# Two linear-attention blocks and a quantised feed-forward over 256-token tiles

A Trainium2 kernel in raw Bass, and a series of changes to it. Each change is traced through the code, then its result is given.

The kernel processes 32 tiles of 256 tokens, each as two chunks of 128. Every compute engine walks the same step list through `walk`: `PREPARE` and `FIRST`, then a hardware loop over `BODY`, then `LAST` and `FINISH`, and each engine performs only the steps for which it has a function. Each step outside `NO_BANK` owns one unit, and unit u lives in bank u % 8. PE fills a bank and raises `full`, and the last reader raises `empty`, which `take` and `done` wait on. Named semaphores such as `x3_ready`, `b_ready` and `table_loaded` order SBUF buffers between PE, VectorE, ScalarE, GpSimd and the SP queue that loads inputs and stores results.

## The inputs

The reference program's inputs, by name, type and shape:

~~~text
L0_attn_a_x: float32 [4, 2048, 512]
L0_attn_a_Wq: float32 [512, 1024]
L0_attn_a_Wk: float32 [512, 1024]
L0_attn_a_Wv: float32 [512, 1024]
L0_attn_a_Wo: float32 [1024, 512]
L0_attn_a_bo: float32 [512]
L0_attn_b_q_w: float32 [512, 512]
L0_attn_b_k_w: float32 [512, 512]
L0_attn_b_v_w: float32 [512, 512]
L0_attn_b_Wq: float32 [16, 16, 32]
L0_attn_b_Wk: float32 [16, 16, 32]
L0_attn_b_g_w: float32 [256, 512]
L0_attn_b_g_b: float32 [256]
L0_attn_b_base_decay_logits: float32 [16, 16]
L0_attn_b_out_w: float32 [512, 512]
L0_attn_b_out_b: float32 [512]
L0_attn_b_ln_g: float32 [512]
L0_attn_b_ln_b: float32 [512]
L0_ffn_rhs: float32 [512, 512]
~~~

## The kernel

This version passes the check below. Parts that the changes do not touch are left out, as marked.

~~~python
from contextlib import ExitStack
import numpy as np
import concourse.bass as bass
from concourse import mybir
F32 = mybir.dt.float32
F16 = mybir.dt.float16
BF16 = mybir.dt.bfloat16
U32 = mybir.dt.uint32
ALU = mybir.AluOpType
ACT = mybir.ActivationFunctionType
AX_X = mybir.AxisListType.X
ABSMAX = bass.bass_isa.ReduceOp.absmax
P = 128
BATCH, SEQ, D = 4, 2048, 512
KD = D // P
T = 256
C = T // P
TILES = BATCH * SEQ // T
PER_SEQ = SEQ // T
HA, DA = 16, 64
PAIRS = HA // 2
VA = DA + 1
GROUPS = [(0, 1, 2), (3, 4, 5), (6, 7)]
INNER_A = HA * DA
KA = INNER_A // P
EPS_A = 0.001
HB, DB, R = 16, 32, 16
BB = HB * DB // P
HPB = HB // BB
MID = 64
LN_EPS = 1e-5
INT8_MAX = 127.0
MAGIC = 1.5 * 2.0 ** 23
PREPARE = ([("norm_a", c) for c in range(C)] + [("xT_a", c) for c in range(C)]
           + [("v_a", c, g) for c in range(C) for g in range(2)])
FINISH = [(n, 1, c) for c in range(C) for n in ("norm_f", "qT_f", "mm_f")]
BODY = [("norm_f", 1, 0), ("qk_a", 0), ("qk_a", 1), ("qk_a", 2), ("norm_f", 1, 1), ("qk_a", 3), ("qk_a", 4),
        ("qT_f", 1, 0), ("qk_a", 5), ("mm_f", 1, 0), ("bias_a", 0), ("qT_f", 1, 1), ("qk_a", 6), ("mm_f", 1, 1),
        ("bias_a", 1), ("kt_a", 0, 0), ("s_a", 0, 0, 0), ("s_a", 0, 0, 1), ("qk_a", 7),
        ("kt_a", 0, 1), ("s_a", 0, 1, 0), ("s_a", 0, 1, 1),
        ("o_a", 0, 0), ("s_a", 0, 2, 0), ("s_a", 0, 2, 1), ("u_a", 0, 0), ("o_a", 0, 1), ("u_a", 0, 1),
        ("o_a", 0, 2), ("u_a", 0, 2),
        ("kt_a", 1, 0), ("s_a", 1, 0, 0), ("s_a", 1, 0, 1), ("kt_a", 1, 1), ("aT_a", 0, 0), ("aT_a", 0, 1),
        ("s_a", 1, 1, 0), ("s_a", 1, 1, 1), ("norm_a", 0), ("o_a", 1, 0), ("wo_a", 0), ("norm_f", 0, 0),
        ("s_a", 1, 2, 0), ("s_a", 1, 2, 1), ("xT_a", 0), ("u_a", 1, 0), ("o_a", 1, 1), ("u_a", 1, 1),
        ("norm_a", 1), ("qT_f", 0, 0), ("o_a", 1, 2), ("mm_f", 0, 0), ("u_a", 1, 2), ("keep_a",),
        ("aT_a", 1, 0), ("v_a", 0, 0), ("aT_a", 1, 1), ("norm_b", 0), ("wo_a", 1), ("xT_b", 0), ("xT_a", 1),
        ("norm_f", 0, 1), ("v_a", 0, 1), ("v_b", 0), ("g_b", 0), ("v_a", 1, 0), ("qT_f", 0, 1), ("v_a", 1, 1),
        ("mm_f", 0, 1), ("norm_b", 1),
        ("q_b", 0), ("q_b", 1), ("k_b", 0), ("k_b", 1), ("xT_b", 1),
        ("q2_b", 0), ("q2_b", 1), ("k2_b", 0), ("qr_b", 0), ("k2_b", 1), ("qr_b", 1), ("g_b", 1), ("kr_b", 0),
        ("v_b", 1), ("kT_b", 0), ("kr_b", 1), ("s_b", 0, 0), ("s_b", 0, 1), ("s_b", 0, 2), ("s_b", 0, 3),
        ("kT_b", 1), ("y_b", 0, 0), ("y_b", 0, 1), ("u_b", 0), ("s_b", 1, 0), ("s_b", 1, 1), ("out_b", 0), ("s_b", 1, 2), ("s_b", 1, 3), ("norm_o", 0),
        ("y_b", 1, 0), ("y_b", 1, 1), ("u_b", 1), ("out_b", 1), ("norm_o", 1)]
FIRST = [s for s in BODY if s not in FINISH]
LAST = [s for s in BODY if s not in PREPARE]
NO_BANK = ("norm_a", "norm_f", "norm_b", "norm_o", "keep_a", "bias_a", "q2_b", "k2_b")
BANKS = 8
SETUP_UNITS = 25
def units(order):
    return [s for s in order if s[0] not in NO_BANK]
USES = len(units(BODY)) // BANKS
assert len(units(BODY)) % BANKS == 0
LEAD = [(PREPARE, -1, SETUP_UNITS), (FIRST, 0, SETUP_UNITS + len(units(PREPARE)))]
LOOP_UNITS = LEAD[1][2] + len(units(FIRST))
TAIL = [(LAST, TILES - 1, LOOP_UNITS + (TILES - 2) * len(units(BODY)))]
TAIL.append((FINISH, TILES, TAIL[0][2] + len(units(LAST))))
def hybrid_kernel(nc, x, Wq, Wk, Wv, Wo, bo, q_w, k_w, v_w, Wqr, Wkr, g_w, g_b, logits, out_w, out_b, ln_g, ln_b,
                  rhs, tables, out):
    ctx = ExitStack()
    with ctx:
        def sb(name, shape, dt=F32):
            return ctx.enter_context(nc.sbuf_tensor(name, shape, dt))
        def sem(name):
            return ctx.enter_context(nc.semaphore(name))
# ... lines 76 to 85 left out
        SQ, SK, SV, SO, SBQ, SBK, SBV, SBG = range(8)
# ... lines 87 to 132 left out
        def part(at, *shape):
            n = int(np.prod(shape))
            names = "abcd"[:len(shape)]
            return region[:, at:at + n].rearrange(f"p ({' '.join(names)}) -> p {' '.join(names)}",
                                                  **dict(zip(names, shape)))
        def halves(at, *shape):
            n = int(np.prod(shape)) // 2
            return region[:, at:at + n].bitcast(F16).rearrange("p (k t) -> p k t", k=shape[0])
# ... lines 141 to 166 left out
        ps = [ctx.enter_context(nc.psum_tensor(f"bank{i}", [P, 512], F32)) for i in range(BANKS)]
# ... lines 168 to 217 left out
        def after_setup(eng):
            for n in ready:
                eng.wait_ge(ready[n], 1)
        class Tile:
# ... lines 222 to 235 left out
                    self.dmas, self.next_dmas, self.tiles = t * 16 + 16, t * 16 + 32, t + 1
                self.prev, self.chunk, self.next = v[0:C], v[C:2 * C], v[2 * C:3 * C]
                self.first = not looped and t <= 0
                self.final = not looped and t == TILES
            def take(self, *step):
                u = self.taken[self.unit[step] % BANKS] = self.unit[step]
                if u >= BANKS:
                    self.eng.wait_ge(empty[u % BANKS], self.use[u // BANKS])
                return ps[u % BANKS], full[u % BANKS]
            def bank(self, *step):
                u = self.unit[step]
                return ps[u % BANKS], full[u % BANKS]
            def read(self, *step):
                u = self.unit[step]
                self.eng.wait_ge(full[u % BANKS], self.use[u // BANKS + 1])
                return ps[u % BANKS], empty[u % BANKS]
            def done(self, *step):
                u = self.unit[step]
                if self.taken.get(u % BANKS, u) > u:
                    return
                self.eng.wait_ge(empty[u % BANKS], self.use[u // BANKS + 1])
        def run(eng, steps_of):
            def walk(t, order):
                steps = steps_of(t)
                for name, *at in order:
                    if name in steps:
                        steps[name](*at)
            for order, t, base in LEAD:
                walk(Tile(eng, order, t, base), order)
            with eng.Fori(1, TILES - 1) as it:
                walk(Tile(eng, BODY, it, LOOP_UNITS, True), BODY)
            for order, t, base in TAIL:
                walk(Tile(eng, order, t, base), order)
        NAT = [("q", Wq, SQ), ("k", Wk, SK), ("v", Wv, SV), ("o", Wo, SO)]
        TRN = [("bq", q_w, SBQ), ("bk", k_w, SBK), ("bv", v_w, SBV), ("g", g_w, SBG), ("out", out_w, None)]
        parts = {"q": wa["q"], "k": wa["k"], "v": wa["v"], "o": wo, "bq": wb["q"], "bk": wb["k"], "bv": wb["v"],
                 "g": wg}
        TASKS = NAT + TRN + [("rhs", rhs, None)]
        block = ctx.enter_context(nc.Block())
        @block.sync
        def _(sp):
            for row, src in ((bo_row, bo), (outb_row, out_b), (lng_row, ln_g), (lnb_row, ln_b), (gb_row, g_b)):
                sp.dma_start(row[:, :], src.rearrange("(a n) -> a n", a=1).to_broadcast([P, src.shape[0]]))\
                    .then_inc(s_row, 16)
            sp.wait_ge(s_zero, 2)
            for hl in range(HPB):
                for dst, src in ((0, Wqr), (2, Wkr)):
# ... lines 283 to 286 left out
                                 logits.rearrange("(b l) r -> l r b", l=HPB)[hl]).then_inc(s_logit, 16)
            for n, (name, src, _) in enumerate(TASKS):
                if n >= 2:
                    sp.wait_ge(s_read, n - 1)
                rows = src.shape[0] // P
                sp.dma_start(stage[n % 2][:, 0:rows * src.shape[1]].rearrange("p (k n) -> p k n", k=rows),
                             src.rearrange("(k p) n -> p k n", p=P)).then_inc(s_load[n % 2], 16)
            for c in range(C):
                sp.dma_start(ffn[:, c, :], ln_b.rearrange("(a n) -> a n", a=1).to_broadcast([P, D]))\
                    .then_inc(out_free[c], 16)
            def load_x(t):
                sp.dma_start(xin[:, :, :], x[t].rearrange("(c p) d -> p c d", p=P)).then_inc(x_loaded, 16)
            def load_table(t):
                sp.dma_start(table[:, :], tables[t]).then_inc(table_loaded, 16)
            def store(t, counts):
                for c in range(C):
                    sp.wait_ge(out_ready, counts[c])
                    sp.dma_start(out[t][c * P:(c + 1) * P, :], ffn[:, c, :]).then_inc(out_free[c], 16)
            def next_loads(t, counts, after):
                sp.wait_ge(xhat["a"], counts[1])
                sp.wait_ge(xbias, counts[1])
                load_x(t)
                sp.wait_ge(x3_ready, counts[1])
                sp.wait_ge(b_ready, after)
                load_table(t)
            sp.wait_ge(kdec_used, 1)
            load_x(0)
            load_table(0)
            next_loads(1, [c + 1 for c in range(C)], C + 1)
            with sp.Fori(1, TILES - 1) as it:
                prev = [sp.snap(it * C + (c + 1 - C)) for c in range(C)]
                counts = [sp.snap(it * C + (c + 1)) for c in range(C)]
                after = sp.snap(it * C + (C + 1))
                store(it - 1, prev)
                next_loads(it + 1, counts, after)
            for t in (TILES - 2, TILES - 1):
                store(t, [C * t + c + 1 for c in range(C)])
            for c in range(C):
                sp.wait_ge(out_free[c], 16 * (TILES + 1))
        @block.gpsimd
        def _(pool):
            pool.memset(scores[:, :, :], 0.0).then_inc(s_zero, 1)
            pool.memset(logit[:, :], 0.0).then_inc(s_zero, 1)
            pool.memset(ident[:, :], 0.0).then_inc(s_pool, 1)
            pool.memset(causal[:, :], 1.0).then_inc(s_pool, 1)
            pool.memset(blocks[:, :], 0.0).then_inc(s_pool, 1)
            pool.memset(zero[:, :], 0.0)
            pool.memset(half[:, :], -0.5)
            pool.memset(eps[:, :], LN_EPS)
            for g in range(2):
                pool.memset(state_a[:, g * PAIRS // 2:(g + 1) * PAIRS // 2, :], 0.0).then_inc(kept_a, 1)
            pool.memset(state_b[:, :, :], 0.0).then_inc(b_ready, 1)
            pool.wait_ge(s_pool, 3)
            pool.affine_select(out=ident[:, :], in_=ident[:, :], compare_op=ALU.not_equal, fill=1.0, base=0,
# ... lines 341 to 359 left out
            def steps_of(t):
                def inverse_std(n, c, counts):
                    pool.wait_ge(mv[n], counts[c])
                    pool.tensor_tensor(var_eps[:, c:c + 1], mean_var[:, c, 1:2], eps[:, :], ALU.add)\
                        .then_inc(ve[n], 1)
                    pool.wait_ge(ve[n], counts[c])
                    pool.tensor_tensor(rstd[:, c:c + 1], var_eps[:, c:c + 1], half[:, :], ALU.pow)\
                        .then_inc(rs[n], 1)
                def norm_a(c):
                    inverse_std("a", c, t.next)
                def bias_a(c):
                    if not t.first:
                        pool.wait_ge(out_ready, t.prev[c])
                    pool.wait_ge(x_loaded, t.dmas)
                    pool.tensor_tensor(xw[:, c, :], xin[:, c, :], bo_row[:, :], ALU.add).then_inc(xbias, 1)
                def keep_a():
                    t.done("u_a", 1, 2)
                    pool.wait_ge(table_loaded, t.dmas)
                    for g in range(2):
                        h = slice(g * PAIRS // 2, (g + 1) * PAIRS // 2)
                        pool.tensor_tensor(state_a[:, h, :], state_a[:, h, :],
                                           keep[:, :, None].to_broadcast([P, PAIRS // 2, 2 * VA]), ALU.mult)\
                            .then_inc(kept_a, 1)
                def norm_f(w, c):
                    inverse_std(f"f{w}", c, t.prev if w else t.chunk)
                def mm_f(w, c):
                    t.done("mm_f", w, c)
                    if w == 0:
                        pool.tensor_tensor(xw[:, c, :], xw[:, c, :], xh[:, c, :], ALU.add).then_inc(x2_ready, 1)
                    else:
                        pool.wait_ge(x3_ready, t.prev[c])
                        pool.tensor_tensor(ffn[:, c, :], xw[:, c, :], ffn[:, c, :], ALU.add).then_inc(out_ready, 1)
                def norm_b(c):
                    inverse_std("b", c, t.chunk)
                def xT_b(c):
                    t.read("xT_b", c)
                    pool.tensor_tensor(xh[:, c, :], xh[:, c, :], outb_row[:, :], ALU.add).then_inc(xh_bias, 1)
                def g_b(c):
                    pool.wait_ge(gate_ready, t.chunk[c])
                    pool.tensor_tensor(gate[:, c, :], gate[:, c, :], k_decay[:, :], ALU.mult)\
                        .then_inc(gate_k_ready, 1)
                def qr_b(i):
                    if i == 1:
                        t.read("qr_b", 1)
                        for c in range(C):
                            z = zero[:, :, None].to_broadcast([P, HB, DB - R])
                            pool.tensor_tensor(khat[:, c, :, R:DB], z, z, ALU.add).then_inc(pads_zero, 1)
                def u_b(c):
                    t.done("u_b", c)
                    pool.wait_ge(b_ready, t.chunk[c])
                    pool.tensor_tensor(state_b[:, :, :], state_b[:, :, :], u_tmp, ALU.add).then_inc(b_added, 1)
                    pool.wait_ge(b_added, t.chunk[c])
                    decay = pool.tensor_tensor(state_b[:, :, :], state_b[:, :, :],
                                               decay128[:, :, None].to_broadcast([P, BB, P]), ALU.mult)
                    if c < C - 1:
                        decay.then_inc(b_ready, 1)
                    else:
                        decay.then_inc(b_decayed, 1)
                        pool.wait_ge(b_decayed, t.tiles)
                        pool.tensor_tensor(state_b[:, :, :], state_b[:, :, :],
                                           keep[:, :, None].to_broadcast([P, BB, P]), ALU.mult)\
                            .then_inc(b_ready, 1)
                def norm_o(c):
                    inverse_std("o", c, t.chunk)
                    pool.wait_ge(xhat["o"], t.chunk[c])
                    pool.tensor_tensor(xh[:, c, :], xh[:, c, :], lng_row[:, :], ALU.mult).then_inc(lg_done, 1)
                    pool.wait_ge(lg_done, t.chunk[c])
                    pool.tensor_tensor(xh[:, c, :], xh[:, c, :], lnb_row[:, :], ALU.add).then_inc(lb_done, 1)
                    pool.wait_ge(lb_done, t.chunk[c])
                    pool.tensor_tensor(xw[:, c, :], xw[:, c, :], xh[:, c, :], ALU.add).then_inc(x3_ready, 1)
# ... lines 430 to 433 left out
        def _(pe):
            def transposes(bank, src, n, id_):
                for i in range(n):
                    last = nc.tensor.transpose(bank[:, i * P:(i + 1) * P], src(i), id_)
                return last
            unit = [0]
            def take():
                u = unit[0]
                unit[0] += 1
                if u >= BANKS:
                    pe.wait_ge(empty[u % BANKS], u // BANKS)
                return ps[u % BANKS], full[u % BANKS]
            pe.wait_ge(s_pool, 10)
            pe.wait_ge(rank_ready, 1)
            for j in range(4):
                bank, f = take()
                transposes(bank, lambda b: rank_n[:, j, b, :], BB, ident[:, :]).then_inc(f, 1)
            pe.wait_ge(kdec_ready, 1)
            bank, f = take()
            transposes(bank, lambda b: k_decay_t[:, b, :], BB, ident[:, :]).then_inc(f, 1)
            for n, (name, src, slot) in enumerate(TASKS):
                if name not in ("bq", "bk", "bv", "g", "out"):
# ... lines 456 to 459 left out
                for k in range(KD):
                    bank, f = take()
                    transposes(bank, lambda i: st[:, i, k * P:(k + 1) * P], rows, ident[:, :]).then_inc(f, 1)
            assert unit[0] == SETUP_UNITS
            after_setup(pe)
            def three_pass(o, a, b, first, last):
                nc.tensor.matmul(o, a[0], b[0], start=first, stop=False)
                nc.tensor.matmul(o, a[0], b[1], start=False, stop=False)
                return nc.tensor.matmul(o, a[1], b[0], start=False, stop=last)
            def steps_of(t):
                def x_part(k, s, hi=xT_hi, lo=xT_lo):
                    return hi[:, k, s], lo[:, k, s]
                def xa_part(k, s):
                    return x_part(k, s, xaT_hi, xaT_lo)
                def w_part(w, k, s):
                    return w[0][:, k, s], w[1][:, k, s]
                def tok(c):
                    return slice(c * P, (c + 1) * P)
                def xT_a(c):
                    bank, f = t.take("xT_a", c)
                    pe.wait_ge(xhat["a"], t.next[c])
                    transposes(bank, lambda k: ffn[:, c, k * P:(k + 1) * P], KD, ident[:, :]).then_inc(f, 1)
                def qk_a(m):
                    bank, f = t.take("qk_a", m)
                    for j, n in enumerate("qk"):
                        for k in range(KD):
                            last = three_pass(bank[:, j * T:(j + 1) * T], w_part(wa[n], k, tok(m)),
                                              xa_part(k, slice(0, T)), k == 0, k == KD - 1)
                    last.then_inc(f, 1)
                def v_a(c, g):
                    bank, f = t.take("v_a", c, g)
                    t.done("xT_a", c)
                    for k in range(KD):
                        last = three_pass(bank[:, :], xa_part(k, tok(c)), w_part(wa["v"], k, slice(g * 512, g * 512 + 512)),
                                          k == 0, k == KD - 1)
                    last.then_inc(f, 1)
                def kt_a(c, g):
                    bank, f = t.take("kt_a", c, g)
                    if c == 0:
                        t.done("qk_a", 4 * g + 3)
                    transposes(bank, lambda i: qk[:, 4 * g + i, 1, tok(c)], 4, ident[:, :]).then_inc(f, 1)
                def s_a(c, g, p):
                    bank, f = t.take("s_a", c, g, p)
                    h = slice(64 * p, 64 * p + 64)
                    for i, m in enumerate(GROUPS[g]):
                        last = nc.tensor.matmul(bank[:, i * P:(i + 1) * P], qk[h, m, 1, tok(c)], qk[h, m, 0, tok(c)],
                                                start=True, stop=True)
                    last.then_inc(f, 1)
                def o_a(c, g):
                    bank, f = t.take("o_a", c, g)
                    if c == 0:
                        pe.wait_ge(kept_a, t.chunk[1])
                    else:
                        t.done("u_a", 0, g)
                    for p in range(2):
                        t.done("s_a", c, g, p)
                    for i, m in enumerate(GROUPS[g]):
                        at = i * 2 * VA
                        nc.tensor.matmul(bank[:, at:at + 2 * VA], qk[:, m, 0, tok(c)], state_a[:, m, :],
                                         start=True, stop=False, skip_group_check=True)
                        for p in range(2):
                            last = nc.tensor.matmul(bank[:, at + p * VA:at + (p + 1) * VA],
# ... lines 522 to 524 left out
                    last.then_inc(f, 1)
                def u_a(c, g):
                    bank, f = t.take("u_a", c, g)
                    if g == 0:
# ... lines 529 to 534 left out
                    last.then_inc(f, 1)
                def aT_a(c, g):
                    bank, f = t.take("aT_a", c, g)
                    t.done("o_a", c, 1 if g == 0 else 2)
                    transposes(bank, lambda i: attn[:, (4 * g + i) * P:(4 * g + i + 1) * P], 4, ident[:, :])\
                        .then_inc(f, 1)
                def wo_a(c):
                    bank, f = t.take("wo_a", c)
                    for g in range(2):
                        t.done("aT_a", c, g)
                    for k in range(KA):
                        last = three_pass(bank[:, :], (aT_hi[:, k, :], aT_lo[:, k, :]), w_part(wo, k, slice(0, D)),
                                          k == 0, k == KA - 1)
                    last.then_inc(f, 1)
                def qT_f(w, c):
                    bank, f = t.take("qT_f", w, c)
                    pe.wait_ge(quantised[w], (t.prev if w else t.chunk)[c])
                    transposes(bank[:, 0:256].bitcast(BF16), lambda k: xq[:, c, k * P:(k + 1) * P], KD,
                               ident_b[:, :]).then_inc(f, 1)
                def mm_f(w, c):
                    bank, f = t.take("mm_f", w, c)
                    t.done("qT_f", w, c)
                    for k in range(KD):
                        last = nc.tensor.matmul(bank[:, :], xqT[:, k, :], rhs_q[:, k, :], start=k == 0,
                                                stop=k == KD - 1)
                    last.then_inc(f, 1)
                def xT_b(c):
                    bank, f = t.take("xT_b", c)
                    pe.wait_ge(xhat["b"], t.chunk[c])
                    transposes(bank, lambda k: xh[:, c, k * P:(k + 1) * P], KD, ident[:, :]).then_inc(f, 1)
                def qk_b(n, i, c):
                    if c == 0:
# ... lines 567 to 575 left out
                    if c > 0:
                        last.then_inc(f, 1)
                def v_b(c):
                    bank, f = t.take("v_b", c)
                    t.done("xT_b", c)
                    for k in range(KD):
                        last = three_pass(bank[:, :], x_part(k, tok(c)), w_part(wb["v"], k, slice(0, D)),
                                          k == 0, k == KD - 1)
                    last.then_inc(f, 1)
                def g_b(c):
                    bank, f = t.take("g_b", c)
                    t.done("xT_b", c)
                    for k in range(KD):
                        last = three_pass(bank[:, 0:HB * R], x_part(k, tok(c)), w_part(wg, k, slice(0, HB * R)),
                                          k == 0, k == KD - 1)
                    last.then_inc(f, 1)
                def kr_b(c):
                    bank, f = t.take("kr_b", c)
                    for i in range(2):
                        t.done("k_b", i)
                    for b in range(BB):
                        for j in range(2):
                            last = nc.tensor.matmul(
                                bank[:, b * 64:(b + 1) * 64], rot[:, 1, j, b, tok(c)],
                                rankk[:, j, b, :],
                                start=j == 0, stop=j == 1)
                    last.then_inc(f, 1)
                def qr_b(i):
                    bank, f = t.take("qr_b", i)
                    t.done("q_b", i)
                    for b in range(2):
                        for j in range(2):
                            last = nc.tensor.matmul(bank[:, b * T:(b + 1) * T], rankq[:, j, 2 * i + b, :],
                                                    rot[:, 0, j, 2 * i + b, :], start=j == 0, stop=j == 1)
                    last.then_inc(f, 1)
                def kT_b(c):
                    bank, f = t.take("kT_b", c)
                    t.done("kr_b", c)
                    pe.wait_ge(pads_zero, t.chunk[c])
                    transposes(bank, lambda b: khat[:, c, HPB * b:HPB * b + HPB, :].rearrange("p h e -> p (h e)"),
                               BB, ident[:, :]).then_inc(f, 1)
                def s_b(c, l):
                    bank, f = t.take("s_b", c, l)
                    if l == 0:
# ... lines 620 to 626 left out
                    last.then_inc(f, 1)
                def y_b(c, i):
                    bank, f = t.take("y_b", c, i)
                    t.done("v_b", c)
                    pe.wait_ge(b_ready, t.chunk[c])
                    for j in range(2):
                        nc.tensor.matmul(bank[:, j * P:(j + 1) * P], state_b[:, 2 * i + j, :], qh[:, 2 * i + j, tok(c)],
# ... lines 634 to 642 left out
                    last.then_inc(f, 1)
                def u_b(c):
                    bank, f = t.take("u_b", c)
                    for b in range(BB):
                        last = nc.tensor.matmul(bank[:, b * P:(b + 1) * P],
                                                khat[:, c, HPB * b:HPB * b + HPB, :].rearrange("p h e -> p (h e)"),
                                                vb[:, c, b * P:(b + 1) * P], start=True, stop=True)
                    last.then_inc(f, 1)
                def out_b(c):
                    bank, f = t.take("out_b", c)
                    for i in range(2):
                        t.done("y_b", c, i)
                    for k in range(KD):
                        last = nc.tensor.matmul(bank[:, :], yT[:, c, k, :], wout[:, k, :], start=k == 0,
                                                stop=k == KD - 1)
                    last.then_inc(f, 1)
# ... lines 659 to 665 left out
        def _(act):
# ... lines 667 to 670 left out
            for n, (name, src, slot) in enumerate(TASKS):
# ... lines 672 to 679 left out
                else:
                    n_out = src.shape[0]
                    for k in range(KD):
                        act.wait_ge(full[u % BANKS], u // BANKS + 1)
                        nc.scalar.activation(parts[name][0][:, k, :], ps[u % BANKS][:, 0:n_out], ACT.Copy, scale=s)\
                            .then_inc(w_hi, 1)
                        u += 1
            act.wait_ge(w_hi, 4 + 4 * KD)
            nc.scalar.activation(row_scale[:, 0:1], ident[:, 0:1], ACT.Copy).then_inc(ready["act"], 1)
            after_setup(act)
            def steps_of(t):
                def xT(n, c, hi):
                    bank, _ = t.read(n, c)
                    nc.scalar.activation(hi[:, :, c * P:(c + 1) * P], bank[:, :].rearrange("p (k t) -> p k t", k=KD),
                                         ACT.Copy).then_inc(hi_done[n], 1)
                def v_a(c, g):
                    bank, e = t.read("v_a", c, g)
                    nc.scalar.activation(va[:, c, 8 * g:8 * g + 8, 0:DA], bank[:, :].rearrange("p (h e) -> p h e", h=8),
                                         ACT.Copy).then_inc(e, 1)
                def kt_a(c, g):
                    bank, e = t.read("kt_a", c, g)
                    nc.scalar.activation(ktok[:, g * 512:(g + 1) * 512], bank[:, :], ACT.Copy).then_inc(e, 1)
                def aT_a(c, g):
                    bank, _ = t.read("aT_a", c, g)
                    nc.scalar.activation(aT_hi[:, 4 * g:4 * g + 4, :], bank[:, :].rearrange("p (k t) -> p k t", k=4),
                                         ACT.Copy).then_inc(hi_done[f"aT_a{g}"], 1)
                def norm_f(w, c):
                    act.wait_ge(shifted[w], (t.prev if w else t.chunk)[c])
                    nc.scalar.activation(xq[:, c, :], xh[:, c, :], ACT.Copy, bias=-MAGIC).then_inc(quantised[w], 1)
                def qT_f(w, c):
                    bank, e = t.read("qT_f", w, c)
                    nc.scalar.activation(xqT[:, :, :].rearrange("p k t -> p (k t)"), bank[:, 0:256].bitcast(BF16),
                                         ACT.Copy).then_inc(e, 1)
                def v_b(c):
                    bank, e = t.read("v_b", c)
                    nc.scalar.activation(vb[:, c, :], bank[:, :], ACT.Copy, scale=unscale[:, SBV:SBV + 1])\
                        .then_inc(e, 1)
                def g_b(c):
                    t.done("g_b", c)
                    nc.scalar.activation(gate[:, c, :], gate[:, c, :], ACT.Sigmoid).then_inc(gate_ready, 1)
                def kT_b(c):
                    bank, e = t.read("kT_b", c)
                    nc.scalar.activation(khT[:, c, :, :].rearrange("p b s -> p (b s)"), bank[:, :], ACT.Copy)\
                        .then_inc(e, 1)
                def y_b(c, i):
                    bank, e = t.read("y_b", c, i)
                    nc.scalar.activation(yT[:, c, 2 * i:2 * i + 2, :].rearrange("p k t -> p (k t)"), bank[:, 0:2 * P],
                                         ACT.Copy).then_inc(e, 1)
                return dict(xT_a=lambda c: xT("xT_a", c, xaT_hi), v_a=v_a, kt_a=kt_a, aT_a=aT_a, norm_f=norm_f, qT_f=qT_f,
                            xT_b=lambda c: xT("xT_b", c, xT_hi), v_b=v_b, g_b=g_b, kT_b=kT_b, y_b=y_b)
            run(act, steps_of)
        @block.vector
        def _(dve):
            steps_done = [0]
            def link(ins):
                steps_done[0] += 1
                ins.then_inc(s_dve, 1)
                dve.wait_ge(s_dve, steps_done[0])
            def powers_of(table, squares):
                link(nc.vector.memset(table[:, :, 0:1], 1.0))
                for n in range(7):
                    w = 1 << n
                    link(nc.vector.tensor_tensor(table[:, :, w:2 * w], table[:, :, 0:w],
                                                 squares[:, n, :, None].to_broadcast([P, BB, w]), ALU.mult))
                    link(nc.vector.tensor_tensor(squares[:, n + 1, :], squares[:, n, :], squares[:, n, :], ALU.mult))
            dve.wait_ge(s_exp, 1)
            link(nc.vector.tensor_scalar(squares_i[:, 0, :], squares_i[:, 0, :], 1.0, None, ALU.add))
# ... lines 747 to 773 left out
            for n, (name, src, slot) in enumerate(TASKS):
# ... lines 775 to 804 left out
                else:
                    for k in range(KD):
                        bank, f, e = ps[u % BANKS], full[u % BANKS], empty[u % BANKS]
                        dve.wait_ge(f, u // BANKS + 1)
                        if name == "out":
                            nc.vector.tensor_copy(wout[:, k, :], bank[:, :]).then_inc(e, 1)
# ... lines 811 to 827 left out
            def steps_of(t):
                def heads(v, n, w):
                    return v.rearrange("p (h w) -> p h w", h=n, w=w)
                def normalise(n, c, src, dst, counts):
                    nc.vector.bn_stats(stats[:, c, :], src).then_inc(stat[n], 1)
                    dve.wait_ge(stat[n], counts[c])
                    nc.vector.tensor_copy(carrier[:, :], eps[:, :])
                    nc.vector.bn_aggr(mean_var[:, c, :], stats[:, c, :]).then_inc(mv[n], 1)
                    dve.wait_ge(mv[n], counts[c])
                    dve.wait_ge(rs[n], counts[c])
                    nc.vector.tensor_scalar(dst, src, mean_var[:, c, 0:1], rstd[:, c:c + 1], ALU.subtract, ALU.mult)\
                        .then_inc(xhat[n], 1)
                def norm_a(c):
                    if c == 0:
                        dve.wait_ge(x_loaded, t.next_dmas)
                    dve.wait_ge(out_free[c], 16 if t.first else t.dmas)
                    normalise("a", c, xin[:, c, :], ffn[:, c, :], t.next)
                def low_part(n, c, hi, lo, counts):
                    bank, e = t.read(n, c)
                    dve.wait_ge(hi_done[n], counts[c])
                    s = slice(c * P, (c + 1) * P)
                    nc.vector.tensor_tensor(lo[:, :, s], heads(bank[:, :], KD, P), hi[:, :, s], ALU.subtract)\
                        .then_inc(e, 1)
                def qk_a(m):
                    bank, e = t.read("qk_a", m)
                    nc.vector.tensor_scalar(qk[:, m, 0, :], bank[:, 0:T], 0.0, eps_q[:, :], ALU.max, ALU.add)
                    nc.vector.tensor_scalar(qk[:, m, 1, :], bank[:, T:2 * T], 0.0, eps_k[:, :], ALU.max, ALU.add)\
                        .then_inc(e, 1)
                def s_a(c, g, p):
                    bank, e = t.read("s_a", c, g, p)
                    n = len(GROUPS[g])
                    nc.vector.tensor_tensor(heads(scores[:, 2 * (g % 2) + p, 0:n * P], n, P),
                                            heads(bank[:, 0:n * P], n, P),
                                            causal[:, None, :].to_broadcast([P, n, P]), ALU.mult).then_inc(e, 1)
                def o_a(c, g):
                    bank, e = t.read("o_a", c, g)
                    n = 2 * len(GROUPS[g])
                    o = heads(bank[:, 0:n * VA], n, VA)
                    nc.vector.reciprocal(recip_d[:, g, 0:n], o[:, :, DA]).then_inc(rd[g], 1)
                    dve.wait_ge(rd[g], t.chunk[c])
                    at = 2 * GROUPS[g][0] * DA
                    nc.vector.tensor_tensor(heads(attn[:, at:at + n * DA], n, DA), o[:, :, 0:DA],
                                            recip_d[:, g, 0:n, None].to_broadcast([P, n, DA]), ALU.mult).then_inc(e, 1)
                def u_a(c, g):
                    bank, e = t.read("u_a", c, g)
                    if c == 0:
# ... lines 874 to 882 left out
                    last.then_inc(e, 1)
                def aT_a(c, g):
                    bank, e = t.read("aT_a", c, g)
                    dve.wait_ge(hi_done[f"aT_a{g}"], t.chunk[c])
                    k = slice(4 * g, 4 * g + 4)
                    nc.vector.tensor_tensor(aT_lo[:, k, :], heads(bank[:, :], 4, P), aT_hi[:, k, :], ALU.subtract)\
                        .then_inc(e, 1)
                def wo_a(c):
                    bank, e = t.read("wo_a", c)
                    dve.wait_ge(xbias, t.chunk[c])
                    nc.vector.scalar_tensor_tensor(xw[:, c, :], bank[:, :], unscale_vo[:, :], xw[:, c, :],
                                                   ALU.mult, ALU.add).then_inc(e, 1)
                def norm_f(w, c):
                    counts = t.prev if w else t.chunk
                    if w == 0:
                        t.done("wo_a", c)
                    else:
                        dve.wait_ge(x3_ready, counts[c])
                    n, at = f"f{w}", slice(c, c + 1)
                    normalise(n, c, xw[:, c, :], xh[:, c, :], counts)
                    dve.wait_ge(xhat[n], counts[c])
                    nc.vector.tensor_reduce(amax[:, at], xh[:, c, :], AX_X, ALU.max, apply_absolute_value=True)\
                        .then_inc(am[w], 1)
                    dve.wait_ge(am[w], counts[c])
                    nc.vector.tensor_scalar(row_scale[:, at], amax[:, at], 1e-12, 1.0 / INT8_MAX, ALU.max, ALU.mult)\
                        .then_inc(rsc[w], 1)
                    dve.wait_ge(rsc[w], counts[c])
                    nc.vector.reciprocal(inv_scale[:, at], row_scale[:, at]).then_inc(isc[w], 1)
                    dve.wait_ge(isc[w], counts[c])
                    nc.vector.tensor_scalar(xh[:, c, :], xh[:, c, :], inv_scale[:, at], MAGIC, ALU.mult, ALU.add)\
                        .then_inc(shifted[w], 1)
                def mm_f(w, c):
                    bank, e = t.read("mm_f", w, c)
                    to = ffn if w else xh
                    if t.final:
                        dve.wait_ge(out_free[c], 16 * TILES)
                    nc.vector.scalar_tensor_tensor(to[:, c, :], bank[:, :], row_scale[:, c:c + 1], rs_row[:, :],
                                                   ALU.mult, ALU.mult).then_inc(e, 1)
                def norm_b(c):
                    dve.wait_ge(x2_ready, t.chunk[c])
                    normalise("b", c, xw[:, c, :], xh[:, c, :], t.chunk)
# ... lines 924 to 932 left out
                def g_b(c):
                    bank, e = t.read("g_b", c)
                    nc.vector.scalar_tensor_tensor(gate[:, c, :], bank[:, 0:HB * R], unscale[:, SBG:SBG + 1],
                                                   gb_row[:, :], ALU.mult, ALU.add).then_inc(e, 1)
                def kr_b(c):
                    bank, e = t.read("kr_b", c)
                    dve.wait_ge(gate_k_ready, t.chunk[c])
                    nc.vector.tensor_tensor(khat[:, c, :, 0:R], heads(bank[:, 0:HB * R], HB, R),
                                            heads(gate[:, c, :], HB, R), ALU.mult).then_inc(e, 1)
                def qr_b(i):
                    bank, e = t.read("qr_b", i)
                    b = slice(2 * i, 2 * i + 2)
                    nc.vector.tensor_tensor(qh[:, b, :].rearrange("p b (c t) -> p b c t", c=C),
                                            bank[:, :].rearrange("p (b c t) -> p b c t", b=2, c=C),
                                            q_decay[:, b, None, :].to_broadcast([P, 2, C, P]), ALU.mult)\
                        .then_inc(e, 1)
                def s_b(c, l):
                    bank, e = t.read("s_b", c, l)
                    if c > 0 and l == 0:
                        t.read("y_b", c - 1, 1)
                    nc.vector.tensor_tensor(heads(scores[:, l, :], BB, P), heads(bank[:, :], BB, P),
                                            causal[:, None, :].to_broadcast([P, BB, P]), ALU.mult).then_inc(e, 1)
                def u_b(c):
                    bank, e = t.read("u_b", c)
                    nc.vector.tensor_tensor(u_tmp, heads(bank[:, :], BB, P),
                                            blocks[:, None, :].to_broadcast([P, BB, P]), ALU.mult).then_inc(e, 1)
                def out_b(c):
                    bank, e = t.read("out_b", c)
                    dve.wait_ge(xh_bias, t.chunk[c])
                    nc.vector.tensor_tensor(xh[:, c, :], bank[:, :], xh[:, c, :], ALU.add).then_inc(e, 1)
                def norm_o(c):
                    t.done("out_b", c)
                    normalise("o", c, xh[:, c, :], xh[:, c, :], t.chunk)
# ... lines 966 to 985 left out
_INS = ["L0_attn_a_x", "L0_attn_a_Wq", "L0_attn_a_Wk", "L0_attn_a_Wv", "L0_attn_a_Wo", "L0_attn_a_bo",
# ... lines 987 to 989 left out
def kernel(**inputs):
# ... lines 991 to 994 left out
    for name in _INS:
# ... lines 996 to 999 left out
        args.append(nc.dram_tensor(f"in_{name}", a.shape, mybir.dt.from_np(a.dtype), kind="ExternalInput").ap())
    arrays["in_tables"] = rope_tables()
    args.append(nc.dram_tensor("in_tables", arrays["in_tables"].shape, F32, kind="ExternalInput").ap())
    out = nc.dram_tensor("out_0", (TILES, T, D), F32, kind="ExternalOutput").ap()
# ... lines 1004 to 1007 left out
~~~

## The check

Each version is built for the chip and then run in the instruction-level simulator with its race detector on. The run must end, and the outputs must be finite and agree with the reference within bounds. A version can fail by a data race (a PSUM bank conflict among them), a semaphore race, a deadlock, NaN or inf, wrong values, a read of memory that it has not written, or a refusal by the build. The simulator fills memory that was never written with NaN and refuses most reads of bytes that still belong to an earlier tile.

## Change 1, to the kernel above

~~~diff
--- before.py
+++ after.py
@@ -34,10 +34,10 @@
 PREPARE = ([("norm_a", c) for c in range(C)] + [("xT_a", c) for c in range(C)]
            + [("v_a", c, g) for c in range(C) for g in range(2)])
 FINISH = [(n, 1, c) for c in range(C) for n in ("norm_f", "qT_f", "mm_f")]
-BODY = [("norm_f", 1, 0), ("qk_a", 0), ("qk_a", 1), ("qk_a", 2), ("norm_f", 1, 1), ("qk_a", 3), ("qk_a", 4),
-        ("qT_f", 1, 0), ("qk_a", 5), ("mm_f", 1, 0), ("bias_a", 0), ("qT_f", 1, 1), ("qk_a", 6), ("mm_f", 1, 1),
-        ("bias_a", 1), ("kt_a", 0, 0), ("s_a", 0, 0, 0), ("s_a", 0, 0, 1), ("qk_a", 7),
-        ("kt_a", 0, 1), ("s_a", 0, 1, 0), ("s_a", 0, 1, 1),
+BODY = [("norm_f", 1, 0), ("qk_a", 0), ("norm_f", 1, 1), ("qk_a", 1), ("qk_a", 2), ("qT_f", 1, 0), ("qk_a", 3),
+        ("mm_f", 1, 0), ("bias_a", 0), ("qk_a", 4), ("qT_f", 1, 1), ("qk_a", 5), ("mm_f", 1, 1), ("bias_a", 1),
+        ("qk_a", 6), ("kt_a", 0, 0), ("qk_a", 7),
+        ("s_a", 0, 0, 0), ("s_a", 0, 0, 1), ("kt_a", 0, 1), ("s_a", 0, 1, 0), ("s_a", 0, 1, 1),
         ("o_a", 0, 0), ("s_a", 0, 2, 0), ("s_a", 0, 2, 1), ("u_a", 0, 0), ("o_a", 0, 1), ("u_a", 0, 1),
         ("o_a", 0, 2), ("u_a", 0, 2),
         ("kt_a", 1, 0), ("s_a", 1, 0, 0), ("s_a", 1, 0, 1), ("kt_a", 1, 1), ("aT_a", 0, 0), ("aT_a", 0, 1),
~~~

This change reorders the start of `BODY`, moving `norm_f(1, 1)`, `qT_f(1, 0)` and `mm_f(1, 0)` earlier among the `qk_a` steps and placing `qk_a(7)` directly after `kt_a(0, 0)`, ahead of `s_a(0, 0, 0)`. Two things are to be checked: whether every `qk` slice that `kt_a` and `s_a` read is written and waited for, and whether `xqT` keeps chunk 0 until `mm_f(1, 0)` has read it.

VectorE's `qk_a(m)` writes `qk[:, m, 0, :]` and `qk[:, m, 1, :]` for all 256 tokens, and its second `tensor_scalar` raises `empty`. `kt_a(0, 0)` waits for `qk_a(3)` through `t.done("qk_a", 4 * g + 3)`, and `kt_a(0, 1)` for `qk_a(7)`. In `BODY`, `qk_a(3)` has unit offset 4 and `kt_a(0, 0)` offset 11; that bank is retaken only at offset 12, so `done` really waits. In `FIRST` the offsets are 3 and 7. VectorE's queue is FIFO, so slices 0 to 3 are complete. `s_a(0, 0, p)` needs slices 0 to 2 and follows; groups 1 and 2 follow `kt_a(0, 1)`.

ScalarE writes `xqT` in `qT_f`, and PE reads it in `mm_f` after `t.done("qT_f", w, c)`. The list keeps `qT_f(1, 0)`, `mm_f(1, 0)`, `qT_f(1, 1)` in that order. ScalarE overwrites chunk 0 only after `full` from the transposes of `qT_f(1, 1)`. The Trainium skill's page "TensorE: Matmul & The Clock Gate" says matmuls complete in program order, so `mm_f(1, 0)` has read chunk 0 by then.

Verdict: it passes the check.

Result: the version passed the check.

## Change 2, to the kernel above

~~~diff
--- before.py
+++ after.py
@@ -33,19 +33,20 @@
 MAGIC = 1.5 * 2.0 ** 23
 PREPARE = ([("norm_a", c) for c in range(C)] + [("xT_a", c) for c in range(C)]
            + [("v_a", c, g) for c in range(C) for g in range(2)])
-FINISH = [(n, 1, c) for c in range(C) for n in ("norm_f", "qT_f", "mm_f")]
-BODY = [("norm_f", 1, 0), ("qk_a", 0), ("qk_a", 1), ("qk_a", 2), ("norm_f", 1, 1), ("qk_a", 3), ("qk_a", 4),
-        ("qT_f", 1, 0), ("qk_a", 5), ("mm_f", 1, 0), ("bias_a", 0), ("qT_f", 1, 1), ("qk_a", 6), ("mm_f", 1, 1),
+FINISH = [(n, 1, c) for c in range(C) for n in ("norm_f", "round_f", "qT_f", "mm_f")]
+BODY = [("norm_f", 1, 0), ("qk_a", 0), ("qk_a", 1), ("qk_a", 2), ("norm_f", 1, 1), ("round_f", 1, 0), ("qk_a", 3),
+        ("qT_f", 1, 0), ("qk_a", 4), ("mm_f", 1, 0), ("bias_a", 0), ("round_f", 1, 1), ("qk_a", 5), ("qT_f", 1, 1), ("qk_a", 6),
+        ("mm_f", 1, 1),
         ("bias_a", 1), ("kt_a", 0, 0), ("s_a", 0, 0, 0), ("s_a", 0, 0, 1), ("qk_a", 7),
-        ("kt_a", 0, 1), ("s_a", 0, 1, 0), ("s_a", 0, 1, 1),
+        ("s_a", 0, 1, 0), ("s_a", 0, 1, 1), ("kt_a", 0, 1),
         ("o_a", 0, 0), ("s_a", 0, 2, 0), ("s_a", 0, 2, 1), ("u_a", 0, 0), ("o_a", 0, 1), ("u_a", 0, 1),
         ("o_a", 0, 2), ("u_a", 0, 2),
         ("kt_a", 1, 0), ("s_a", 1, 0, 0), ("s_a", 1, 0, 1), ("kt_a", 1, 1), ("aT_a", 0, 0), ("aT_a", 0, 1),
-        ("s_a", 1, 1, 0), ("s_a", 1, 1, 1), ("norm_a", 0), ("o_a", 1, 0), ("wo_a", 0), ("norm_f", 0, 0),
-        ("s_a", 1, 2, 0), ("s_a", 1, 2, 1), ("xT_a", 0), ("u_a", 1, 0), ("o_a", 1, 1), ("u_a", 1, 1),
-        ("norm_a", 1), ("qT_f", 0, 0), ("o_a", 1, 2), ("mm_f", 0, 0), ("u_a", 1, 2), ("keep_a",),
-        ("aT_a", 1, 0), ("v_a", 0, 0), ("aT_a", 1, 1), ("norm_b", 0), ("wo_a", 1), ("xT_b", 0), ("xT_a", 1),
-        ("norm_f", 0, 1), ("v_a", 0, 1), ("v_b", 0), ("g_b", 0), ("v_a", 1, 0), ("qT_f", 0, 1), ("v_a", 1, 1),
+        ("s_a", 1, 1, 0), ("s_a", 1, 1, 1), ("norm_a", 0), ("o_a", 1, 0), ("wo_a", 0), ("norm_f", 0, 0), ("round_f", 0, 0),
+        ("s_a", 1, 2, 0), ("s_a", 1, 2, 1), ("xT_a", 0), ("o_a", 1, 1), ("u_a", 1, 0), ("u_a", 1, 1),
+        ("norm_a", 1), ("o_a", 1, 2), ("u_a", 1, 2), ("keep_a",), ("qT_f", 0, 0),
+        ("aT_a", 1, 0), ("v_a", 0, 0), ("mm_f", 0, 0), ("aT_a", 1, 1), ("v_a", 0, 1), ("norm_b", 0), ("wo_a", 1), ("xT_b", 0), ("xT_a", 1),
+        ("norm_f", 0, 1), ("round_f", 0, 1), ("v_b", 0), ("g_b", 0), ("v_a", 1, 0), ("qT_f", 0, 1), ("v_a", 1, 1),
         ("mm_f", 0, 1), ("norm_b", 1),
         ("q_b", 0), ("q_b", 1), ("k_b", 0), ("k_b", 1), ("xT_b", 1),
         ("q2_b", 0), ("q2_b", 1), ("k2_b", 0), ("qr_b", 0), ("k2_b", 1), ("qr_b", 1), ("g_b", 1), ("kr_b", 0),
@@ -54,7 +55,7 @@
         ("y_b", 1, 0), ("y_b", 1, 1), ("u_b", 1), ("out_b", 1), ("norm_o", 1)]
 FIRST = [s for s in BODY if s not in FINISH]
 LAST = [s for s in BODY if s not in PREPARE]
-NO_BANK = ("norm_a", "norm_f", "norm_b", "norm_o", "keep_a", "bias_a", "q2_b", "k2_b")
+NO_BANK = ("norm_a", "norm_f", "round_f", "norm_b", "norm_o", "keep_a", "bias_a", "q2_b", "k2_b")
 BANKS = 8
 SETUP_UNITS = 25
 def units(order):
@@ -307,7 +308,6 @@
                 sp.wait_ge(xbias, counts[1])
                 load_x(t)
                 sp.wait_ge(x3_ready, counts[1])
-                sp.wait_ge(b_ready, after)
                 load_table(t)
             sp.wait_ge(kdec_used, 1)
             load_x(0)
@@ -500,6 +500,8 @@
                     transposes(bank, lambda i: qk[:, 4 * g + i, 1, tok(c)], 4, ident[:, :]).then_inc(f, 1)
                 def s_a(c, g, p):
                     bank, f = t.take("s_a", c, g, p)
+                    if c == 0:
+                        t.done("qk_a", GROUPS[g][-1])
                     h = slice(64 * p, 64 * p + 64)
                     for i, m in enumerate(GROUPS[g]):
                         last = nc.tensor.matmul(bank[:, i * P:(i + 1) * P], qk[h, m, 1, tok(c)], qk[h, m, 0, tok(c)],
@@ -703,7 +705,7 @@
                     bank, _ = t.read("aT_a", c, g)
                     nc.scalar.activation(aT_hi[:, 4 * g:4 * g + 4, :], bank[:, :].rearrange("p (k t) -> p k t", k=4),
                                          ACT.Copy).then_inc(hi_done[f"aT_a{g}"], 1)
-                def norm_f(w, c):
+                def round_f(w, c):
                     act.wait_ge(shifted[w], (t.prev if w else t.chunk)[c])
                     nc.scalar.activation(xq[:, c, :], xh[:, c, :], ACT.Copy, bias=-MAGIC).then_inc(quantised[w], 1)
                 def qT_f(w, c):
@@ -725,7 +727,7 @@
                     bank, e = t.read("y_b", c, i)
                     nc.scalar.activation(yT[:, c, 2 * i:2 * i + 2, :].rearrange("p k t -> p (k t)"), bank[:, 0:2 * P],
                                          ACT.Copy).then_inc(e, 1)
-                return dict(xT_a=lambda c: xT("xT_a", c, xaT_hi), v_a=v_a, kt_a=kt_a, aT_a=aT_a, norm_f=norm_f, qT_f=qT_f,
+                return dict(xT_a=lambda c: xT("xT_a", c, xaT_hi), v_a=v_a, kt_a=kt_a, aT_a=aT_a, round_f=round_f, qT_f=qT_f,
                             xT_b=lambda c: xT("xT_b", c, xT_hi), v_b=v_b, g_b=g_b, kT_b=kT_b, y_b=y_b)
             run(act, steps_of)
         @block.vector
~~~

This change splits ScalarE's rounding into `round_f`, reorders `BODY`, adds a `qk_a` wait to `s_a`, and drops the `b_ready` wait before `load_table`. Two things are to be checked: whether `s_a(0, 1, p)`, now ahead of `kt_a(0, 1)`, reads only finished `qk` slices, and whether `x3_ready` alone implies that every read of `table`, including `keep` in `u_b`, has ended.

`s_a(0, 1, p)` reads slices 3, 4 and 5, and its new line `t.done("qk_a", GROUPS[g][-1])` names `qk_a(5)`. In `BODY`, `qk_a(5)` has unit offset 7 and `s_a(0, 1, 0)` offset 15, the same bank. There `done` returns early, but `t.take` has just waited for `empty` at `self.use[u // BANKS]`, the count that releases offset 7. In `FIRST` the offsets are 5 and 11, and `done` waits itself. VectorE's queue is FIFO, so slices 3 and 4 are finished as well.

`x3_ready` rises at the last GpSimd instruction of `norm_o(c)`, and `counts[1]` is 2 for tile 0. `("u_b", 1)` stands before `("norm_o", 1)`, so the multiply by `keep` is issued first. The Trainium skill's page "GPSIMD Engine Reference" says a core starts the next instruction after finishing its share, and completion needs all eight cores, so the count implies the multiply has ended. VectorE's steps, `q2_b` and `k2_b` included, precede its own `norm_o(1)`, whose `mv["o"]` GpSimd awaits. `table` is free.

Verdict: it passes the check.

Result: the version passed the check.

## Change 3, to the kernel above

~~~diff
--- before.py
+++ after.py
@@ -34,24 +34,25 @@
 PREPARE = ([("norm_a", c) for c in range(C)] + [("xT_a", c) for c in range(C)]
            + [("v_a", c, g) for c in range(C) for g in range(2)])
 FINISH = [(n, 1, c) for c in range(C) for n in ("norm_f", "qT_f", "mm_f")]
-BODY = [("norm_f", 1, 0), ("qk_a", 0), ("qk_a", 1), ("qk_a", 2), ("norm_f", 1, 1), ("qk_a", 3), ("qk_a", 4),
-        ("qT_f", 1, 0), ("qk_a", 5), ("mm_f", 1, 0), ("bias_a", 0), ("qT_f", 1, 1), ("qk_a", 6), ("mm_f", 1, 1),
-        ("bias_a", 1), ("kt_a", 0, 0), ("s_a", 0, 0, 0), ("s_a", 0, 0, 1), ("qk_a", 7),
+BODY = [("norm_f", 1, 0), ("qk_a", 0), ("qk_a", 1), ("norm_f", 1, 1), ("qk_a", 2), ("qk_a", 3), ("qT_f", 1, 0),
+        ("qk_a", 4), ("mm_f", 1, 0), ("bias_a", 0), ("qT_f", 1, 1), ("qk_a", 5), ("mm_f", 1, 1), ("bias_a", 1),
+        ("qk_a", 6), ("kt_a", 0, 0), ("s_a", 0, 0, 0), ("s_a", 0, 0, 1), ("qk_a", 7),
         ("kt_a", 0, 1), ("s_a", 0, 1, 0), ("s_a", 0, 1, 1),
         ("o_a", 0, 0), ("s_a", 0, 2, 0), ("s_a", 0, 2, 1), ("u_a", 0, 0), ("o_a", 0, 1), ("u_a", 0, 1),
         ("o_a", 0, 2), ("u_a", 0, 2),
         ("kt_a", 1, 0), ("s_a", 1, 0, 0), ("s_a", 1, 0, 1), ("kt_a", 1, 1), ("aT_a", 0, 0), ("aT_a", 0, 1),
-        ("s_a", 1, 1, 0), ("s_a", 1, 1, 1), ("norm_a", 0), ("o_a", 1, 0), ("wo_a", 0), ("norm_f", 0, 0),
-        ("s_a", 1, 2, 0), ("s_a", 1, 2, 1), ("xT_a", 0), ("u_a", 1, 0), ("o_a", 1, 1), ("u_a", 1, 1),
+        ("s_a", 1, 1, 0), ("s_a", 1, 1, 1), ("norm_a", 0), ("wo_a", 0), ("norm_f", 0, 0),
+        ("o_a", 1, 0), ("s_a", 1, 2, 0), ("s_a", 1, 2, 1), ("xT_a", 0), ("u_a", 1, 0), ("o_a", 1, 1), ("u_a", 1, 1),
         ("norm_a", 1), ("qT_f", 0, 0), ("o_a", 1, 2), ("mm_f", 0, 0), ("u_a", 1, 2), ("keep_a",),
-        ("aT_a", 1, 0), ("v_a", 0, 0), ("aT_a", 1, 1), ("norm_b", 0), ("wo_a", 1), ("xT_b", 0), ("xT_a", 1),
+        ("aT_a", 1, 0), ("aT_a", 1, 1), ("v_a", 0, 0), ("norm_b", 0), ("wo_a", 1), ("xT_b", 0), ("xT_a", 1),
         ("norm_f", 0, 1), ("v_a", 0, 1), ("v_b", 0), ("g_b", 0), ("v_a", 1, 0), ("qT_f", 0, 1), ("v_a", 1, 1),
         ("mm_f", 0, 1), ("norm_b", 1),
         ("q_b", 0), ("q_b", 1), ("k_b", 0), ("k_b", 1), ("xT_b", 1),
-        ("q2_b", 0), ("q2_b", 1), ("k2_b", 0), ("qr_b", 0), ("k2_b", 1), ("qr_b", 1), ("g_b", 1), ("kr_b", 0),
+        ("q2_b", 0), ("q2_b", 1), ("qr_b", 0), ("k2_b", 0), ("qr_b", 1), ("k2_b", 1), ("g_b", 1), ("kr_b", 0),
         ("v_b", 1), ("kT_b", 0), ("kr_b", 1), ("s_b", 0, 0), ("s_b", 0, 1), ("s_b", 0, 2), ("s_b", 0, 3),
-        ("kT_b", 1), ("y_b", 0, 0), ("y_b", 0, 1), ("u_b", 0), ("s_b", 1, 0), ("s_b", 1, 1), ("out_b", 0), ("s_b", 1, 2), ("s_b", 1, 3), ("norm_o", 0),
-        ("y_b", 1, 0), ("y_b", 1, 1), ("u_b", 1), ("out_b", 1), ("norm_o", 1)]
+        ("kT_b", 1), ("y_b", 0, 0), ("y_b", 0, 1), ("u_b", 0), ("s_b", 1, 0), ("out_b", 0), ("norm_o", 0),
+        ("s_b", 1, 1), ("s_b", 1, 2), ("s_b", 1, 3),
+        ("y_b", 1, 0), ("y_b", 1, 1), ("out_b", 1), ("norm_o", 1), ("u_b", 1)]
 FIRST = [s for s in BODY if s not in FINISH]
 LAST = [s for s in BODY if s not in PREPARE]
 NO_BANK = ("norm_a", "norm_f", "norm_b", "norm_o", "keep_a", "bias_a", "q2_b", "k2_b")
~~~

This change reorders steps throughout `BODY`, among them `qr_b` ahead of `k2_b`, `wo_a(0)` ahead of `o_a(1, 0)`, and `u_b(1)` after `norm_o(1)`. Two things are to be checked: whether `u_tmp` and `keep` stay intact until GpSimd's `u_b(1)` has read them, and whether `qr_b` overwrites nothing that the later `k2_b` steps still need.

VectorE writes `u_tmp` in `u_b(1)`, now the last entry, and GpSimd reads it after `t.done("u_b", c)`. VectorE's next step is the following list's `norm_f(1, 0)`. It fills `stats`, `carrier` and `mean_var`, then stops at `dve.wait_ge(rs[n], counts[c])` for GpSimd's `ALU.pow`, which is queued behind GpSimd's `u_b(1)`. No later VectorE write comes before that read. `keep` changes with `load_table`, held by `sp.wait_ge(b_ready, after)`: `b_ready` starts at 1 and gains 2 per tile, the second from the multiply by `keep`, so tile 0 ends at 3, which is `C + 1`.

VectorE's `qr_b(i)` writes `qh[:, b, :]`, GpSimd's writes `khat[:, c, :, R:DB]`, and PE's reads `rot[:, 0, j, 2 * i + b, :]`. `k_b` holds unit offsets 61 and 62, while `qr_b` takes 64 and 65. The `k_b` banks are retaken at 69 and 70, after both `k2_b` entries and behind `take`'s `empty` wait. PE's `qr_b` waits for the earlier release of its own bank and for `q_b`, both owed to earlier entries, so it neither disturbs nor blocks `k2_b`.

Verdict: it passes the check.

Result: the version passed the check.

## Change 4, on top of change 3

~~~diff
--- before.py
+++ after.py
@@ -34,10 +34,10 @@
 PREPARE = ([("norm_a", c) for c in range(C)] + [("xT_a", c) for c in range(C)]
            + [("v_a", c, g) for c in range(C) for g in range(2)])
 FINISH = [(n, 1, c) for c in range(C) for n in ("norm_f", "qT_f", "mm_f")]
-BODY = [("norm_f", 1, 0), ("qk_a", 0), ("qk_a", 1), ("norm_f", 1, 1), ("qk_a", 2), ("qk_a", 3), ("qT_f", 1, 0),
-        ("qk_a", 4), ("mm_f", 1, 0), ("bias_a", 0), ("qT_f", 1, 1), ("qk_a", 5), ("mm_f", 1, 1), ("bias_a", 1),
-        ("qk_a", 6), ("kt_a", 0, 0), ("s_a", 0, 0, 0), ("s_a", 0, 0, 1), ("qk_a", 7),
-        ("kt_a", 0, 1), ("s_a", 0, 1, 0), ("s_a", 0, 1, 1),
+BODY = [("norm_f", 1, 0), ("qk_a", 0), ("norm_f", 1, 1), ("qk_a", 1), ("qk_a", 2), ("qT_f", 1, 0), ("qk_a", 3),
+        ("mm_f", 1, 0), ("bias_a", 0), ("qk_a", 4), ("qT_f", 1, 1), ("qk_a", 5), ("mm_f", 1, 1), ("bias_a", 1),
+        ("qk_a", 6), ("kt_a", 0, 0), ("qk_a", 7),
+        ("s_a", 0, 0, 0), ("s_a", 0, 0, 1), ("kt_a", 0, 1), ("s_a", 0, 1, 0), ("s_a", 0, 1, 1),
         ("o_a", 0, 0), ("s_a", 0, 2, 0), ("s_a", 0, 2, 1), ("u_a", 0, 0), ("o_a", 0, 1), ("u_a", 0, 1),
         ("o_a", 0, 2), ("u_a", 0, 2),
         ("kt_a", 1, 0), ("s_a", 1, 0, 0), ("s_a", 1, 0, 1), ("kt_a", 1, 1), ("aT_a", 0, 0), ("aT_a", 0, 1),
~~~

This change reorders the first steps of `BODY`, moving `norm_f(1, 1)` and `mm_f(1, 0)` earlier and placing `qk_a(7)` between `kt_a(0, 0)` and `s_a(0, 0, 0)`. Two things are to be checked: whether the waits in `kt_a` still cover every `qk` slice that `s_a` reads, and whether the earlier `norm_f(1, 1)` waits only on steps that other engines can reach.

`kt_a(0, 0)` calls `t.done("qk_a", 4 * g + 3)`, which names `qk_a(3)`. In `BODY` that step has unit offset 4, `kt_a(0, 0)` has 11, and `qk_a(7)`, now next, has 12. Offset 12 retakes the bank of offset 4, but only after the wait was made. `s_a(0, 0, p)` reads slices 0 to 2 behind that wait on PE. `kt_a(0, 1)` at offset 15 waits for `qk_a(7)` and precedes `s_a(0, 1, p)` with slices 3 to 5 and `s_a(0, 2, p)` with 6 and 7. VectorE finishes `qk_a` steps in list order, so each wait covers all lower slices.

VectorE's `norm_f(1, 1)` waits for `x3_ready` at `t.prev[1]`, raised by the preceding tile's `norm_o(1)`, and for `rs["f1"]`. GpSimd raises the latter in its own `norm_f(1, 1)`, before which this list gives it only `norm_f(1, 0)`. VectorE itself must first pass `qk_a(0)`, whose bank PE fills with no wait on this tile's norms; PE first waits for `quantised[1]` at `qT_f(1, 0)`, offset 3. No circle forms.

Verdict: it passes the check.

Result: the version passed the check.

## Change 5, on top of change 3

~~~diff
--- before.py
+++ after.py
@@ -308,7 +308,6 @@
                 sp.wait_ge(xbias, counts[1])
                 load_x(t)
                 sp.wait_ge(x3_ready, counts[1])
-                sp.wait_ge(b_ready, after)
                 load_table(t)
             sp.wait_ge(kdec_used, 1)
             load_x(0)
~~~

This change removes the `b_ready` wait from `next_loads`, so `load_table` follows the `x3_ready` wait directly. Two things are to be checked: whether the `q2_b` and `k2_b` steps have finished with `table` once `x3_ready` reaches `counts[1]`, and whether the `keep` multiply in `u_b(1)` has finished by then too.

VectorE walks `q2_b` and `k2_b` long before `norm_o(1)`, and its queue is FIFO. GpSimd's `norm_o(1)` waits for `mv["o"]` and `xhat["o"]` from VectorE's `norm_o(1)` before its last instruction raises `x3_ready`. When `x3_ready` reaches `counts[1]`, which is 2 for tile 0, those two steps are done with `table`.

In the version it starts from, the list ends `("out_b", 1), ("norm_o", 1), ("u_b", 1)`. GpSimd therefore raises `x3_ready` to 2 and only afterwards enters `u_b(1)`: it waits for `t.done("u_b", c)`, adds `u_tmp`, waits for `b_added`, decays, waits for `b_decayed`, and then multiplies `state_b` by `keep`.

Meanwhile SP, in `next_loads(1, ...)`, passes `sp.wait_ge(x3_ready, counts[1])` and issues `load_table(1)` at once, which rewrites all of `table`, `keep` included. GpSimd's wait on `table_loaded` in tile 0 is `keep_a`'s, at `t.dmas` = 16; the new load is the increment to 32. Nothing orders that write against the multiply, so the two race, and tile 0's state can be scaled by tile 1's `keep`.

Verdict: it fails with a data race.

Result: the version failed with a data race.

~~~text
RaceCondition: Single-core race (core 0)
READ(table) without proper synchronization with prior op WRITE(table) that updates table_loaded to 32, but this READ only waited on table_loaded >= 16. The prior op is SDMA packets on HWDGE queue of SP (qSPDynamicHW) engines 0,1,2,3,4,5,6,7,8,9,10,11,12,13,14,15 (#32 on engine 0).
Prior Instruction I-97 :  SP DMACopy wait:S[x3_ready]>=2 out=[dt.float32@table_set:[[513, 128], [1, 513]]] in=[dt.float32@in_tables_set+65664:[[513, 128], [1, 513]]] queue=qSPDynamicHW mode=Copy oob_is_err=True cce_op=AluOpType.bypass single_packet=False ant_dge_precooked=True  update:S[table_loaded]+=16
[cut]
~~~

## Change 6, on top of change 3

~~~diff
--- before.py
+++ after.py
@@ -252,8 +252,6 @@
                 return ps[u % BANKS], empty[u % BANKS]
             def done(self, *step):
                 u = self.unit[step]
-                if self.taken.get(u % BANKS, u) > u:
-                    return
                 self.eng.wait_ge(empty[u % BANKS], self.use[u // BANKS + 1])
         def run(eng, steps_of):
             def walk(t, order):
~~~

This change removes the early return from `done`, so every call waits on `empty`, even where the engine has since taken the same bank for a later unit. Two things are to be checked: whether a wait for an older unit is always satisfiable after such a `take`, and whether `self.use[u // BANKS + 1]` names the right count for every `done` call in the lead, loop and tail.

In the printed steps only PE calls `t.take`; on the other engines `self.taken.get(u % BANKS, u)` yields u and the test was never true. On PE the removed test fired where the bank already had a later unit w, at least 8 above u. `take` for w waited for `empty` at `self.use[w // BANKS]`, and w // 8 is at least u // 8 + 1. In the loop, which starts at unit 115, `xT_a(0)` is unit 153 and `aT_a(1, 0)` unit 161, both bank 1. `v_a(0, 0)` then calls `t.done("xT_a", 0)` with index 20, exactly the index `take` used for 161. `empty` only rises, so the wait is already met.

Each unit raises `empty` once when its last reader finishes, so unit u is the (u // 8 + 1)th release of its bank. `self.use[u // BANKS + 1]` is also the entry `read` uses for `full` and `take` uses for unit u + 8. A newly executed wait uses an index no higher than one `take` already evaluated in the same `Tile`, whatever its base in lead, loop or tail.

Verdict: it passes the check.

Result: the version passed the check.
